# A change to a kernel

A Trainium2 kernel in Tile. Each change is traced through the code before it is run; then its result is given, and at the end why.

## The inputs

From the reference program:

~~~python
kernel_name = 'mk_seq_postln_d1_jaxref_r4_567ec6'
~~~

The reference program's inputs, by name, type and shape:

~~~text
L0_attn_x: float32 [16, 512, 256]
L0_attn_in_proj_w: float32 [1024, 256]
L0_attn_conv_w: float32 [512, 1, 4]
L0_attn_conv_b: float32 [512]
L0_attn_x_proj_w: float32 [48, 512]
L0_attn_dt_proj_w: float32 [512, 16]
L0_attn_dt_proj_b: float32 [512]
L0_attn_A_log: float32 [512, 16]
L0_attn_D: float32 [512]
L0_attn_out_proj_w: float32 [256, 512]
L0_attn_conv_b_w: float32 [512, 1, 4]
L0_attn_conv_b_b: float32 [512]
L0_attn_x_proj_b_w: float32 [48, 512]
L0_attn_dt_proj_b_w: float32 [512, 16]
L0_attn_dt_proj_b_b: float32 [512]
L0_attn_A_b_log: float32 [512, 16]
L0_attn_D_b: float32 [512]
L0_ffn_norm_g: float32 [256]
L0_ffn_norm_b: float32 [256]
L0_ffn_slot_g: float32 [256]
L0_ffn_slot_b: float32 [256]
L0_ffn_scale: float32 [1]
L0_ffn_slot_embeds: float32 [16, 64, 256]
L0_ffn_Wg: float32 [16, 256, 512]
L0_ffn_bg: float32 [16, 512]
L0_ffn_Wu: float32 [16, 256, 512]
L0_ffn_bu: float32 [16, 512]
L0_ffn_Wd: float32 [16, 512, 256]
L0_ffn_bd: float32 [16, 256]
~~~

## The kernel

This version passes the check below.

~~~python
from contextlib import ExitStack
from functools import partial
import concourse.bass as bass
import concourse.tile as tile
from concourse import mybir
from concourse.masks import make_identity
from concourse._compat import with_exitstack
F32 = mybir.dt.float32
AF = mybir.ActivationFunctionType
ALU = mybir.AluOpType
AX = mybir.AxisListType
PSUM = bass.MemoryType.PSUM
DRAM = bass.MemoryType.DRAM
P = 128
L = 512
NL = L // P
DM = 256
NM = DM // P
DI = 512
ND = DI // P
NS = 16
DTR = 16
XB, XC = 32, 64
XW = XC + NS
KW = 4
NE = 16
SL = 64
NSL = NE * SL
NSC = NSL // P
FF = 512
NF = FF // P
EPS = 1e-5
LN_1E12 = 27.631021115928547
HOLD = -1
def row_stats(nc, pool, src, neghalf, tag):
    k = src.shape[1]
    st = pool.tile([P, k, 6], F32, tag=f"{tag}_st", name=f"{tag}_st")
    mv = pool.tile([P, k, 2], F32, tag=f"{tag}_mv", name=f"{tag}_mv")
    rs = pool.tile([P, k], F32, tag=f"{tag}_rs", name=f"{tag}_rs")
    for i in range(k):
        nc.vector.bn_stats(st[:, i, :], src[:, i, :])
        nc.vector.bn_aggr(mv[:, i, :], st[:, i, :])
    nc.gpsimd.tensor_scalar(rs, mv[:, :, 1], EPS, None, ALU.add)
    nc.gpsimd.tensor_tensor(rs, rs, neghalf[:, :k], ALU.pow)
    return mv, rs
def seq_layers(tc, ident, neghalf, a, out):
    nc = tc.nc
    nb = a["x"].shape[0]
    with ExitStack() as ctx:
        drams = ctx.enter_context(tc.tile_pool(name="drams", bufs=1, space=DRAM))
        x1_dram = drams.tile([nb, L, DM], F32, name="x1_dram")
        x2_dram = drams.tile([nb, NM, P, L], F32, name="x2_dram")
        s_dram = drams.tile([nb, NM, P, NSL], F32, name="s_dram")
        e_dram = drams.tile([NE, nb * SL, DM], F32, name="e_dram")
        const = ctx.enter_context(tc.tile_pool(name="m_const", bufs=1))
        p1 = ctx.enter_context(tc.tile_pool(name="m_p1", bufs=1))
        p2 = ctx.enter_context(tc.tile_pool(name="m_p2", bufs=2))
        p3 = ctx.enter_context(tc.tile_pool(name="m_p3", bufs=3))
        dram = ctx.enter_context(tc.tile_pool(name="m_dram", bufs=3, space=DRAM))
        ps = ctx.enter_context(tc.tile_pool(name="m_ps", bufs=3, space=PSUM))
        scan_psum = ctx.enter_context(ExitStack())
        ps_acc = scan_psum.enter_context(tc.tile_pool(name="m_acc", bufs=2, space=PSUM))
        ps_h = scan_psum.enter_context(tc.tile_pool(name="m_h", bufs=3, space=PSUM))
        BANKS = 3
        tail = []
        count = [0]
        def bank(name):
            count[0] += 1
            if tail and count[0] % 8 >= 3:
                return tail[0].tile([P, 512], F32, tag="tps", name=name)
            return ps.tile([P, 512], F32, tag="mps", name=name)
        def load_x(b):
            xt = p2.tile([P, NL, DM], F32, tag="x", name=f"x_{b}")
            nc.sync.dma_start(xt, a["x"][b].rearrange("(c p) d -> p c d", p=P))
            return xt
        xs = {0: load_x(0)}
        outT = const.tile([P, ND, DM], F32, name="outT")
        unit = const.tile([XW, 1], F32, name="unit")
        nc.vector.tensor_copy(unit, ident[:XW, DTR : DTR + 1])
        def channels(src, name):
            t = const.tile([P, src.shape[0] // P], F32, name=name)
            nc.sync.dma_start(t, src.rearrange("(c p) -> p c", p=P))
            return t
        side = []
        for s, m in (("f", ""), ("b", "_b")):
            w = {}
            w["cw"] = const.tile([P, ND, KW], F32, name=f"cw_{s}")
            nc.sync.dma_start(w["cw"], a[f"conv{m}_w"].rearrange("(c p) o j -> p c (o j)", p=P))
            w["cb"] = channels(a[f"conv{m}_b"], f"cb_{s}")
            w["xT"] = const.tile([P, ND, XW], F32, name=f"xpT_{s}")
            src = a[f"x_proj{m}T"].rearrange("(c p) e -> p c e", p=P)
            nc.gpsimd.memset(w["xT"], 0.0)
            nc.sync.dma_start(w["xT"][:, :, :DTR], src[:, :, :DTR])
            nc.sync.dma_start(w["xT"][:, :, XB : XB + NS], src[:, :, DTR : DTR + NS])
            nc.sync.dma_start(w["xT"][:, :, XC:XW], src[:, :, DTR + NS :])
            nc.vector.tensor_scalar(w["xT"][:, :, XC:XW], w["xT"][:, :, XC:XW], 0.5, None, ALU.mult)
            w["dtT"] = const.tile([DTR + 1, DI], F32, name=f"dtT_{s}")
            nc.sync.dma_start(w["dtT"][:DTR, :], a[f"dt_proj{m}T"])
            nc.sync.dma_start(w["dtT"][DTR : DTR + 1, :], a[f"dt_proj{m}_b"].unsqueeze(0))
            w["A"] = const.tile([P, ND, NS], F32, name=f"A_{s}")
            nc.sync.dma_start(w["A"], a[f"A{m}_log"].rearrange("(c p) n -> p c n", p=P))
            nc.scalar.activation(w["A"], w["A"], AF.Exp)
            nc.vector.tensor_scalar(w["A"], w["A"], -1.0, None, ALU.mult)
            w["Ah"] = const.tile([P, ND, NS], F32, name=f"Ah_{s}")
            nc.vector.tensor_scalar(w["Ah"], w["A"], 0.5, None, ALU.mult)
            d = channels(a[f"D{m}"], f"D_{s}")
            w["diagD"] = const.tile([P, ND, P], F32, name=f"diagD_{s}")
            for c in range(ND):
                nc.vector.tensor_scalar(w["diagD"][:, c, :], ident, d[:, c : c + 1], None, ALU.mult)
            side.append(w)
        nc.sync.dma_start(outT, a["out_projT"].rearrange("(c p) o -> p c o", p=P))
        def late(ins):
            return tc.keep_in_program_order(ins)
        def taps(dst, src, w, c, last):
            late(
                nc.scalar.activation(
                    dst, src, AF.Identity, bias=w["cb"][:, c : c + 1], scale=w["cw"][:, c, KW - 1 : KW]
                )
            )
            for j in range(1, KW):
                o = last if j == KW - 1 else dst
                ins = nc.vector.scalar_tensor_tensor(
                    o[:, j:], src[:, : L - j], w["cw"][:, c, KW - 1 - j : KW - j], dst[:, j:], ALU.mult, ALU.add
                )
                if j == 1:
                    late(ins)
        def project(xT, e, name):
            wt = p3.tile([P, NM, P], F32, tag="inw", name=f"w_{name}")
            nc.sync.dma_start(wt, a["in_projT"].rearrange("(k p) e -> p k e", p=P)[:, :, e * P : (e + 1) * P])
            pp = bank(name)
            for k in range(NM):
                nc.tensor.matmul(pp, wt[:, k, :], xT[:, k, :], start=(k == 0), stop=(k == NM - 1))
            return pp
        def prep_forward(b, lo, hi, out):
            xt = xs[b]
            if lo == 0:
                out["xT"] = p1.tile([P, NM, L], F32, tag="xT", name=f"xT_{b}")
                for k in range(NM):
                    yield 1
                    pt = bank(f"ptx_{b}_{k}")
                    for lc in range(NL):
                        nc.tensor.transpose(
                            pt[:, lc * P : (lc + 1) * P], xt[:, lc, k * P : (k + 1) * P], ident
                        )
                    yield HOLD
                    late(nc.scalar.copy(out["xT"][:, k, :], pt))
                out["u"] = p1.tile([P, ND, L], F32, tag="xf", name=f"xf_{b}")
            xT, xf = out["xT"], out["u"]
            for c in range(lo, hi):
                yield 1
                pp = project(xT, c, f"pin_{b}_{c}")
                yield HOLD
                taps(xf[:, c, :], pp, side[0], c, xf[:, c, :])
            if hi == ND:
                yield 0
                late(nc.scalar.activation(xf, xf, AF.Silu))
                yield from project_unit(b, 0, out)
        def turn_back(b, fwd, out):
            xb = p1.tile([P, ND, L], F32, tag="xb", name=f"xb_{b}")
            for c in range(ND):
                yield 1
                pb = bank(f"pb_{b}_{c}")
                taps(pb, fwd["u"][:, c, :], side[1], c, xb[:, c, :])
                nc.scalar.copy(xb[:, c, 0 : KW - 1], pb[:, 0 : KW - 1])
            out["u"] = xb
        def prep_backward(b, fwd, out):
            xb = out["u"]
            res = p1.tile([P, ND, L], F32, tag="res", name=f"res_{b}")
            for c in range(ND):
                yield 1
                pp = project(fwd["xT"], ND + c, f"pres_{b}_{c}")
                yield HOLD
                late(nc.scalar.copy(res[:, c, :], pp))
            yield 0
            late(nc.scalar.activation(xb, xb, AF.Silu))
            with tc.high_priority():
                nc.scalar.activation(res, res, AF.Silu)
            out["res"] = res
            yield from project_unit(b, 1, out)
        def project_unit(b, r, out):
            w = side[r]
            q = f"{b}_{r}"
            yield 1
            px = bank(f"px_{q}")
            for c in range(ND):
                nc.tensor.matmul(
                    px[:XW, :], w["xT"][:, c, :], out["u"][:, c, :], start=(c == 0), stop=(c == ND - 1)
                )
            yield HOLD
            xd = p1.tile([XW, L], F32, tag=f"xd_{r}", name=f"xd_{q}")
            bc = dram.tile([2, NS, L], F32, tag="bc", name=f"bc_{q}")
            if r == 0:
                late(nc.scalar.activation(xd, px[:XW, :], AF.Identity, bias=unit))
            else:
                late(nc.scalar.activation(xd[: XB + NS, :], px[: XB + NS, :], AF.Identity, bias=unit[: XB + NS]))
                nc.scalar.copy(xd[XC:XW, :], px[XC:XW, ::-1])
            nc.sync.dma_start(bc[0], xd[XB : XB + NS, :])
            nc.sync.dma_start(bc[1], xd[XC:XW, :])
            out.update(xd=xd, bc=bc)
        def prep_pair(b, r, p, v):
            w = side[r]
            yield 2
            pzs = []
            for c in (2 * p, 2 * p + 1):
                q = f"{b}_{r}_{c}"
                pz = bank(f"pz_{q}")
                nc.tensor.matmul(
                    pz, w["dtT"][:, c * P : (c + 1) * P], v["xd"][: DTR + 1, :], start=True, stop=True
                )
                pzs.append((c, q, pz))
            yield HOLD
            dts = {}
            for c, q, pz in pzs:
                dts[c] = dt = p2.tile([P, L], F32, tag="dt", name=f"dt_{q}", bufs=4)
                if len(dts) == 1:
                    act = nc.scalar.activation(dt, pz, AF.Softplus)
                    late(act)
                else:
                    with tc.high_priority():
                        nc.scalar.activation(dt, pz, AF.Softplus)
            yield HOLD
            for c, q, pz in pzs:
                dt = dts[c]
                rr = p2.tile([P, L], F32, tag="rr", name=f"rr_{q}", bufs=4)
                if r == 0:
                    edge, o, i = slice(L - 1, L), rr[:, 0 : L - 1][:, ::-1], slice(1, L)
                    ins = [t[:, i][:, ::-1] for t in (dt, pz)]
                else:
                    edge, o, i = slice(0, 1), rr[:, 1:L], slice(0, L - 1)
                    ins = [t[:, i] for t in (dt, pz)]
                nc.gpsimd.memset(rr[:, edge], 0.0)
                late(nc.vector.tensor_tensor_scan(o, ins[0], ins[1], 0.0, ALU.add, ALU.max))
                du = p2.tile([P, L], F32, tag="du", name=f"du_{q}", bufs=4)
                nc.gpsimd.tensor_tensor(du, dt, v["u"][:, c, :], ALU.mult)
                v[c] = (dt, rr, du)
        pending = []
        evictions = []
        def add_up(depth):
            while len(pending) > depth:
                first, unit, last, c, hc, accs, w, u, name, done = pending.pop(0)
                if first:
                    accs[c] = ps_acc.tile([P, L], F32, tag="acc", name=name)
                for j in range(2):
                    late(
                        nc.tensor.matmul(
                            accs[c], ident, hc[:, j, :], start=(first and j == 0), stop=(last and j == 1)
                        )
                    )
                if unit:
                    nc.tensor.matmul(accs[c], w["diagD"][:, c, :], u[:, c, :], start=False, stop=False)
                if last:
                    evictions.append(partial(done, c))
        def evict():
            while evictions:
                evictions.pop(0)()
        def scan_part(b, r, p, v, accs, done, then):
            prep.drain()
            prep.gens += [[1, g] for g in then]
            w = side[r]
            for n in range(0, NS, 2):
                q = f"{b}_{r}_{p}_{n}"
                bs = p3.tile([P, 2, L], F32, tag="bs", name=f"bs_{q}")
                cs = p3.tile([P, 2, L], F32, tag="cs", name=f"cs_{q}", bufs=2)
                for t, rows in ((bs, v["bc"][0, n : n + 2, :]), (cs, v["bc"][1, n : n + 2, :])):
                    nc.sync.dma_start(t, rows.unsqueeze(0).to_broadcast([P, 2, L]))
                for c in (2 * p, 2 * p + 1):
                    dt, rr, du = v[c]
                    db = p3.tile([P, 2, L], F32, tag="db", name=f"db_{q}_{c}")
                    nc.gpsimd.tensor_tensor(db, du.unsqueeze(1).to_broadcast([P, 2, L]), bs, ALU.mult)
                    hg = p3.tile([P, 2, L], F32, tag="hg", name=f"hg_{q}_{c}", bufs=4)
                    for j in range(2):
                        s = slice(n + j, n + j + 1)
                        h = ps_h.tile([P, L], F32, tag="h", name=f"h_{q}_{c}_{j}")
                        nc.scalar.activation(h, dt, AF.Exp, scale=w["A"][:, c, s])
                        th = p3.tile([P, L], F32, tag="th", name=f"th_{q}_{c}_{j}")
                        nc.scalar.activation(th, rr, AF.Tanh, bias=LN_1E12 / 2, scale=w["Ah"][:, c, s])
                        if r == 0:
                            nc.vector.tensor_tensor_scan(h, h, db[:, j, :], 0.0, ALU.mult, ALU.add)
                        else:
                            nc.vector.tensor_tensor_scan(
                                h[:, ::-1], h[:, ::-1], db[:, j, ::-1], 0.0, ALU.mult, ALU.add
                            )
                        nc.vector.scalar_tensor_tensor(hg[:, j, :], th, 1.0, h, ALU.add, ALU.mult)
                    nc.gpsimd.tensor_tensor(hg, hg, cs, ALU.mult)
                    pending.append(
                        (r == n == 0, n == 0, r == 1 and n == NS - 2, c, hg, accs, w, v["u"], f"acc_{q}_{c}", done)
                    )
                    evict()
                    beside_scan()
                    add_up(2)
        class Side:
            def __init__(self):
                self.gens, self.hold, self.need, self.left, self.credit = [], None, 0, 0, 0.0
            def add(self, steps, gen):
                self.gens.append([steps, gen])
            def begin(self, scan_steps):
                self.left, self.credit = scan_steps, 0.0
            def go(self):
                at = count[0]
                mark = next(self.gens[0][1], None)
                if mark == HOLD:
                    self.hold = at if self.hold is None else self.hold
                    return
                self.hold, self.need = None, mark or 0
                if mark is None:
                    self.gens.pop(0)
            def take_up(self):
                if self.hold is not None:
                    self.go()
            def piece(self):
                done = False
                while self.gens and self.hold is None:
                    oldest = min([x.hold for x in sides if x.hold is not None], default=count[0])
                    if count[0] - oldest + self.need > BANKS:
                        break
                    done = True
                    head = self.gens[0]
                    head[0] = max(head[0] - 1, 1)
                    fresh = len(head) == 2
                    if fresh:
                        head.append(True)
                    self.go()
                    if not fresh and (not self.gens or self.gens[0] is head):
                        break
                return done
            def paced_piece(self):
                self.credit = min(self.credit + sum(x[0] for x in self.gens) / max(self.left, 1), 2.0)
                self.left -= 1
                if self.credit >= 1.0 and self.piece():
                    self.credit -= 1.0
            def drain(self):
                while self.gens:
                    for x in sides:
                        x.take_up()
                    self.piece()
        prep, front, back = sides = [Side(), Side(), Side()]
        def beside_scan():
            for x in sides:
                x.take_up()
            prep.piece()
            for x in (front, back) if front.credit > back.credit else (back, front):
                x.paced_piece()
        seT = const.tile([P, NM, NSL], F32, name="seT")
        gain, shift = channels(a["norm_g"], "norm_g"), channels(a["norm_b"], "norm_b")
        biases = {}
        def moe_setup():
            sg, sb = channels(a["slot_g"], "slot_g"), channels(a["slot_b"], "slot_b")
            scale = const.tile([P, 1], F32, name="scale")
            nc.sync.dma_start(scale, a["scale"].unsqueeze(0).to_broadcast([P, 1]))
            for t in (sg, sb):
                nc.vector.tensor_scalar(t, t, scale, None, ALU.mult)
            se = p1.tile([P, NSC, DM], F32, tag="ceo", name="se")
            nc.sync.dma_start(se, a["slot_embeds"].rearrange("e (s) d -> (e s) d").rearrange("(c p) d -> p c d", p=P))
            yield 0
            mv, rs = row_stats(nc, p1, se, neghalf, "se")
            sh = shifts(mv, rs, "se")
            yield 0
            scaled(se, se, sh, rs)
            for k in range(NM):
                for h in range(NSC // 4):
                    yield 1
                    pt = bank(f"pse_{k}_{h}")
                    for j in range(4):
                        nc.tensor.transpose(
                            pt[:, j * P : (j + 1) * P], se[:, h * 4 + j, k * P : (k + 1) * P], ident
                        )
                    yield HOLD
                    nc.scalar.activation(
                        seT[:, k, h * 512 : (h + 1) * 512], pt, AF.Identity, bias=sb[:, k : k + 1], scale=sg[:, k : k + 1]
                    )
            for key in ("bg", "bu"):
                rows = p1.tile([NE * NF, P], F32, tag="et", name=f"{key}_rows", bufs=2)
                nc.sync.dma_start(rows, a[key].rearrange("e (c p) -> (e c) p", p=P))
                yield 1
                pt = bank(f"{key}_ps")
                nc.tensor.transpose(pt[:, : NE * NF], rows, ident[: NE * NF, : NE * NF])
                yield HOLD
                t = const.tile([P, NE * NF], F32, name=f"{key}_cols")
                nc.scalar.copy(t, pt[:, : NE * NF])
                biases[key] = t
        def shifts(mv, rs, tag):
            sh = p2.tile([P, mv.shape[1]], F32, tag=f"{tag}_sh", name=f"{tag}_sh")
            nc.gpsimd.tensor_tensor(sh, mv[:, :, 0], rs, ALU.mult)
            nc.gpsimd.tensor_scalar(sh, sh, -1.0, None, ALU.mult)
            return sh
        def scaled(dst, src, sh, rs):
            for i in range(src.shape[1]):
                ins = nc.scalar.activation(
                    dst[:, i, :], src[:, i, :], AF.Identity, bias=sh[:, i : i + 1], scale=rs[:, i : i + 1]
                )
                if i == 0:
                    late(ins)
        def finish(b, y):
            xt = xs.pop(b)
            for h in range(NL // 2):
                yield 1
                po = bank(f"po_{b}_{h}")
                for i in range(2):
                    lc = 2 * h + i
                    for c in range(ND):
                        nc.tensor.matmul(
                            po[:, i * DM : (i + 1) * DM],
                            y[:, c, lc * P : (lc + 1) * P],
                            outT[:, c, :],
                            start=(c == 0),
                            stop=(c == ND - 1),
                        )
                yield HOLD
                x2 = xt[:, 2 * h : 2 * h + 2, :].rearrange("p c d -> p (c d)")
                late(nc.vector.tensor_tensor(x2, x2, po, ALU.add))
            mv, rs = row_stats(nc, p2, xt, neghalf, "m1")
            sh = shifts(mv, rs, "m1")
            r2 = p2.tile([P, NL], F32, tag="m1_r2", name=f"m1_r2_{b}")
            nc.gpsimd.tensor_tensor(r2, mv[:, :, 1], rs, ALU.mult)
            nc.gpsimd.tensor_tensor(r2, r2, rs, ALU.mult)
            nc.gpsimd.tensor_scalar(r2, r2, EPS, None, ALU.add)
            nc.gpsimd.tensor_tensor(r2, r2, neghalf[:, :NL], ALU.pow)
            yield 0
            scaled(xt, xt, sh, rs)
            nc.scalar.dma_start(x1_dram[b].rearrange("(c p) d -> p c d", p=P), xt)
            yield 0
            xn = p1.tile([P, NL, DM], F32, tag="xn", name=f"xn_{b}")
            for i in range(NL):
                ins = nc.scalar.activation(xn[:, i, :], xt[:, i, :], AF.Identity, scale=r2[:, i : i + 1])
                if i == 0:
                    late(ins)
            x2T = p1.tile([P, NM, L], F32, tag="x2T", name=f"x2T_{b}")
            for k in range(NM):
                yield 1
                pt = bank(f"px2_{b}_{k}")
                for lc in range(NL):
                    nc.tensor.transpose(
                        pt[:, lc * P : (lc + 1) * P], xn[:, lc, k * P : (k + 1) * P], ident
                    )
                yield HOLD
                late(
                    nc.scalar.activation(
                        x2T[:, k, :], pt, AF.Identity, bias=shift[:, k : k + 1], scale=gain[:, k : k + 1]
                    )
                )
            nc.scalar.dma_start(x2_dram[b].rearrange("k p l -> p k l"), x2T)
            yield from dispatch(b, xn, x2T)
        def dispatch(b, xn, x2T):
            for sc in range(NSC):
                i = f"{b}_{sc}"
                yield 1
                pl = bank(f"pl_{i}")
                for k in range(NM):
                    nc.tensor.matmul(
                        pl, seT[:, k, sc * P : (sc + 1) * P], x2T[:, k, :], start=(k == 0), stop=(k == NM - 1)
                    )
                yield HOLD
                nm = p3.tile([P, 1], F32, tag="nm", name=f"nm_{i}")
                late(nc.vector.reduce_max(nm, pl, AX.X, negate=True))
                et = p1.tile([P, L], F32, tag="et", name=f"et_{i}", bufs=2)
                sm = p3.tile([P, 1], F32, tag="sm", name=f"sm_{i}")
                nc.scalar.activation(et, pl, AF.Exp, bias=nm, accum_out=sm)
                nc.vector.reciprocal(sm, sm)
                nc.scalar.activation(et, et, AF.Identity, scale=sm)
                yield 1
                pt = bank(f"pd_{i}")
                for lc in range(NL):
                    nc.tensor.transpose(pt[:, lc * P : (lc + 1) * P], et[:, lc * P : (lc + 1) * P], ident)
                yield HOLD
                if sc % 2 == 0:
                    dis = p1.tile([P, NL, 256], F32, tag="dis", name=f"dis_{i}")
                late(
                    nc.scalar.copy(
                        dis[:, :, (sc % 2) * P : (sc % 2 + 1) * P], pt.rearrange("p (l s) -> p l s", s=P)
                    )
                )
                if sc % 2 == 1:
                    yield 1
                    h = sc // 2
                    pq = bank(f"pq_{i}")
                    for k in range(NM):
                        for lc in range(NL):
                            nc.tensor.matmul(
                                pq[:, k * 256 : (k + 1) * 256],
                                xn[:, lc, k * P : (k + 1) * P],
                                dis[:, lc, :],
                                start=(lc == 0),
                                stop=(lc == NL - 1),
                            )
                    yield HOLD
                    sl = p1.tile([P, NM, 256], F32, tag="sl", name=f"sl_{i}")
                    for k in range(NM):
                        ins = nc.scalar.activation(
                            sl[:, k, :],
                            pq[:, k * 256 : (k + 1) * 256],
                            AF.Identity,
                            bias=shift[:, k : k + 1],
                            scale=gain[:, k : k + 1],
                        )
                        if k == 0:
                            late(ins)
                    nc.scalar.dma_start(s_dram[b, :, :, h * 256 : (h + 1) * 256].rearrange("k p s -> p k s"), sl)
        def experts(g, lo, hi):
            b0, rows = 2 * g, 2 * SL
            needs = []
            for ep in range(lo, hi):
                e0 = 2 * ep
                needs += [("Wg", e0), ("Wg", e0 + 1)]
                for e in (e0, e0 + 1):
                    needs += [("Wu", e), ("Wd", e)]
            got, used = {}, [0]
            def prefetch():
                while len(got) < min(used[0] + 3, len(needs)):
                    key, e = needs[len(got)]
                    t = p2.tile([P, 4 * DM], F32, tag="W", name=f"{key}_{g}_{e}", bufs=3)
                    src = a[key][e]
                    k = src.shape[0] // P
                    t = t.rearrange("p (k f) -> p k f", k=k)
                    nc.sync.dma_start(t, src.rearrange("(k p) f -> p k f", p=P))
                    got[key, e] = t
            def load_slots(ep):
                st = p1.tile([P, NM, 2, 2 * SL], F32, tag="st", name=f"st_{g}_{ep}")
                for k in range(NM):
                    nc.sync.dma_start(
                        st[:, k, :, :],
                        s_dram[b0 : b0 + 2, k, :, ep * 2 * SL : (ep + 1) * 2 * SL].rearrange("b p s -> p b s"),
                    )
                return st
            prefetch()
            st = load_slots(lo)
            yield 0
            eos = []
            def take_out():
                e, po, bd = eos.pop(0)
                eo = p2.tile([P, DM], F32, tag="eo", name=f"eo_{g}_{e}", bufs=1)
                late(nc.vector.tensor_tensor(eo, po[:, :DM], bd, ALU.add))
                nc.sync.dma_start(e_dram[e, b0 * SL : (b0 + 2) * SL, :], eo)
            def up(e, j, st):
                pu = bank(f"pu_{g}_{e}")
                for fc in range(NF):
                    for k in range(NM):
                        nc.tensor.matmul(
                            pu[:, fc * P : (fc + 1) * P],
                            got["Wu", e][:, k, fc * P : (fc + 1) * P],
                            st[:, k, :, j * SL : (j + 1) * SL],
                            start=(k == 0),
                            stop=(k == NM - 1),
                        )
                used[0] += 1
                return pu
            def times(e, ht, pu):
                for fc in range(NF):
                    ins = nc.vector.scalar_tensor_tensor(
                        ht[:, fc, :],
                        pu[:, fc * P : (fc + 1) * P],
                        biases["bu"][:, e * NF + fc : e * NF + fc + 1],
                        ht[:, fc, :],
                        ALU.add,
                        ALU.mult,
                    )
                    if fc == 0:
                        late(ins)
            def down(e, ht):
                bd = p2.tile([P, DM], F32, tag="bd", name=f"bd_{g}_{e}", bufs=1)
                nc.sync.dma_start(bd, a["bd"][e : e + 1, :].to_broadcast([P, DM]))
                po = bank(f"peo_{g}_{e}")
                for fc in range(NF):
                    nc.tensor.matmul(
                        po[:, :DM], ht[:, fc, :], got["Wd", e][:, fc, :], start=(fc == 0), stop=(fc == NF - 1)
                    )
                used[0] += 1
                eos.append((e, po, bd))
            for ep in range(lo, hi):
                e0 = 2 * ep
                yield 2
                pgs = []
                for j in range(2):
                    e = e0 + j
                    pg = bank(f"pg_{g}_{e}")
                    for fc in range(NF):
                        for k in range(NM):
                            nc.tensor.matmul(
                                pg[:, fc * P : (fc + 1) * P],
                                got["Wg", e][:, k, fc * P : (fc + 1) * P],
                                st[:, k, :, j * SL : (j + 1) * SL],
                                start=(k == 0),
                                stop=(k == NM - 1),
                            )
                    pgs.append(pg)
                used[0] += 2
                yield HOLD
                prefetch()
                hts = []
                for j, pg in enumerate(pgs):
                    e = e0 + j
                    ht = p2.tile([P, NF, rows], F32, tag="ht", name=f"ht_{g}_{e}")
                    for fc in range(NF):
                        args = (ht[:, fc, :], pg[:, fc * P : (fc + 1) * P], AF.Gelu)
                        col = biases["bg"][:, e * NF + fc : e * NF + fc + 1]
                        if j == fc == 0:
                            late(nc.scalar.activation(*args, bias=col))
                        else:
                            with tc.high_priority():
                                nc.scalar.activation(*args, bias=col)
                    hts.append(ht)
                for j in range(2):
                    yield 1
                    pu = up(e0 + j, j, st)
                    if j == 1 and ep + 1 < hi:
                        st = load_slots(ep + 1)
                    yield HOLD
                    prefetch()
                    times(e0 + j, hts[j], pu)
                    yield 1
                    down(e0 + j, hts[j])
                    yield HOLD
                    prefetch()
                    take_out()
        def combine(b):
            eo = p1.tile([P, NSC, DM + 1], F32, tag="ceo", name=f"ceo_{b}")
            nc.gpsimd.memset(eo[:, :, DM : DM + 1], 1.0)
            own = e_dram[:, b * SL : (b + 1) * SL, :]
            for j in range(2):
                nc.sync.dma_start(
                    eo[j * SL : (j + 1) * SL, :, :DM],
                    own.rearrange("(c j) s o -> j s c o", j=2)[j],
                )
            x1 = p1.tile([P, NL, DM], F32, tag="cx1", name=f"cx1_{b}")
            nc.sync.dma_start(x1, x1_dram[b].rearrange("(c p) d -> p c d", p=P))
            def load_x2(lc):
                t = p2.tile([P, NM, P], F32, tag="cx2", name=f"cx2_{b}_{lc}")
                nc.sync.dma_start(t, x2_dram[b, :, :, lc * P : (lc + 1) * P].rearrange("k p l -> p k l"))
                return t
            x2 = load_x2(0)
            yield 0
            prev = []
            def take_in():
                lc, po = prev.pop()
                sm = p3.tile([P, 1], F32, tag="csm", name=f"csm_{b}_{lc}")
                late(nc.vector.reciprocal(sm, po[:, DM : DM + 1]))
                nc.vector.scalar_tensor_tensor(
                    x1[:, lc, :], po[:, :DM], sm, x1[:, lc, :], ALU.mult, ALU.add
                )
            for lc in range(NL):
                i = f"{b}_{lc}"
                yield 2
                cls = []
                for h in range(2):
                    cl = bank(f"cl_{i}_{h}")
                    for k in range(NM):
                        nc.tensor.matmul(
                            cl,
                            x2[:, k, :],
                            seT[:, k, h * 512 : (h + 1) * 512],
                            start=(k == 0),
                            stop=(k == NM - 1),
                        )
                    cls.append(cl)
                if lc + 1 < NL:
                    x2 = load_x2(lc + 1)
                yield HOLD
                nm = p3.tile([P, 3], F32, tag="cnm", name=f"cnm_{i}")
                late(nc.vector.reduce_max(nm[:, 0:1], cls[0], AX.X))
                nc.vector.reduce_max(nm[:, 1:2], cls[1], AX.X)
                nc.vector.reduce_max(nm[:, 2:3], nm[:, 0:2], AX.X, negate=True)
                cm = p1.tile([P, NSL], F32, tag="cm", name=f"cm_{i}")
                for h in range(2):
                    nc.scalar.activation(cm[:, h * 512 : (h + 1) * 512], cls[h], AF.Exp, bias=nm[:, 2:3])
                yield 2
                pts = []
                for h in range(NSC // 4):
                    pt = bank(f"ctp_{i}_{h}")
                    for j in range(4):
                        sc = h * 4 + j
                        nc.tensor.transpose(pt[:, j * P : (j + 1) * P], cm[:, sc * P : (sc + 1) * P], ident)
                    pts.append(pt)
                yield HOLD
                ct = p1.tile([P, NSC, P], F32, tag="ct", name=f"ct_{i}")
                for h, pt in enumerate(pts):
                    ins = nc.scalar.copy(ct[:, 4 * h : 4 * h + 4, :], pt.rearrange("p (c n) -> p c n", n=P))
                    if h == 0:
                        late(ins)
                yield 1
                po = bank(f"cpo_{i}")
                for sc in range(NSC):
                    nc.tensor.matmul(
                        po[:, : DM + 1], ct[:, sc, :], eo[:, sc, :], start=(sc == 0), stop=(sc == NSC - 1)
                    )
                prev.append((lc, po))
                yield HOLD
                take_in()
            mv, rs = row_stats(nc, p2, x1, neghalf, "c1")
            sh = shifts(mv, rs, "c1")
            yield 0
            scaled(x1, x1, sh, rs)
            nc.scalar.dma_start(out[b].rearrange("(c p) d -> p c d", p=P), x1)
        FINISH, COMBINE, PAIR = 26, 13, 5
        fwd = {}
        for gen in (prep_forward(0, 0, ND, fwd), prep_pair(0, 0, 0, fwd)):
            prep.add(1, gen)
        prep.drain()
        front.add(8, moe_setup())
        for b in range(nb):
            bwd, nxt, accs = {}, {}, {}
            if b >= 3 and b % 2 == 1:
                g = (b - 3) // 2
                back.add(8 * PAIR, experts(g, 0, 8))
                back.add(COMBINE, combine(2 * g))
                back.add(COMBINE, combine(2 * g + 1))
            front.begin(64)
            back.begin(128 if b % 2 == 1 and b + 1 < nb else 64)
            def gate(c, b=b, accs=accs, bwd=bwd):
                y = bwd["res"]
                late(nc.vector.tensor_tensor(y[:, c, :], y[:, c, :], accs[c], ALU.mult))
                if c == ND - 1:
                    front.add(FINISH, finish(b, y))
                    front.credit = 2.0
            scan_part(
                b, 0, 0, fwd, accs, None, [turn_back(b, fwd, bwd), prep_backward(b, fwd, bwd), prep_pair(b, 1, 0, bwd)]
            )
            scan_part(b, 1, 0, bwd, accs, gate, [prep_pair(b, 0, 1, fwd)])
            then = [prep_pair(b, 1, 1, bwd)]
            if b + 1 < nb:
                xs[b + 1] = load_x(b + 1)
                then.append(prep_forward(b + 1, 0, 2, nxt))
            scan_part(b, 0, 1, fwd, accs, None, then)
            then = [prep_forward(b + 1, 2, ND, nxt), prep_pair(b + 1, 0, 0, nxt)] if b + 1 < nb else []
            scan_part(b, 1, 1, bwd, accs, gate, then)
            front.drain()
            if b % 2 == 0:
                back.drain()
            fwd = nxt
        add_up(0)
        evict()
        scan_psum.close()
        tail.append(ctx.enter_context(tc.tile_pool(name="t_ps", bufs=5, space=PSUM)))
        BANKS = 8
        back.drain()
        front.drain()
        g = nb // 2 - 1
        for gen in (experts(g, 0, 8), combine(2 * g), combine(2 * g + 1)):
            back.add(1, gen)
        back.drain()
@with_exitstack
def seq_postln_kernel(ctx: ExitStack, tc: tile.TileContext, a, out):
    nc = tc.nc
    const = ctx.enter_context(tc.tile_pool(name="const", bufs=1))
    ident = const.tile([P, P], F32, name="ident")
    make_identity(nc, ident)
    neghalf = const.tile([P, NSC], F32, name="neghalf")
    nc.gpsimd.memset(neghalf, -0.5)
    seq_layers(tc, ident, neghalf, a, out)
_ATTN = [
    "x", "conv_w", "conv_b", "dt_proj_b", "A_log", "D",
    "conv_b_w", "conv_b_b", "dt_proj_b_b", "A_b_log", "D_b",
]
_ATTN_T = ["in_proj", "x_proj", "dt_proj", "out_proj", "x_proj_b", "dt_proj_b"]
_FFN = [
    "norm_g", "norm_b", "slot_g", "slot_b", "scale", "slot_embeds", "Wg", "bg", "Wu", "bu", "Wd", "bd",
]
def kernel(**inputs):
    import numpy as _np
    import concourse.bacc as _bacc
    from concourse.bass_utils import run_bass_kernel_spmd as _run
    given = {k: inputs[f"L0_attn_{k}"] for k in _ATTN}
    given |= {f"{k}T": _np.asarray(inputs[f"L0_attn_{k}_w"]).T for k in _ATTN_T}
    given |= {k: inputs[f"L0_ffn_{k}"] for k in _FFN}
    nc = _bacc.Bacc("TRN2", target_bir_lowering=False, num_devices=1)
    arrays, args = {}, {}
    for name, v in given.items():
        v = _np.ascontiguousarray(v)
        arrays[f"in_{name}_dram"] = v
        args[name] = nc.dram_tensor(
            f"in_{name}_dram", v.shape, mybir.dt.from_np(v.dtype), kind="ExternalInput"
        ).ap()
    shape = given["x"].shape
    out = nc.dram_tensor("out_0_dram", shape, F32, kind="ExternalOutput").ap()
    with tile.TileContext(nc) as tc:
        seq_postln_kernel(tc, args, out)
    r = _run(nc, [arrays], core_ids=[0])
    return r.results[0]["out_0_dram"]
~~~

## The check

Each version is built for the chip and then run in the instruction-level simulator with its race detector on. The run must end, and the outputs must be finite and agree with the reference within bounds. A version can fail by a data race, a semaphore race, a deadlock, NaN or inf, wrong values, a read of memory that it has not written, or a refusal by the build. The simulator fills memory that was never written with NaN and refuses most reads of bytes that still belong to an earlier tile. Tile gives a tile its slot at its first write; tiles of one tag take their slots in the order in which the code first writes them, while other ready work may be reordered; a deadlock over slots is found when the kernel is built.

## Change 1, to the kernel above

~~~diff
--- before.py
+++ after.py
@@ -6,6 +6,7 @@
 from concourse.masks import make_identity
 from concourse._compat import with_exitstack
 F32 = mybir.dt.float32
+BF16 = mybir.dt.bfloat16
 AF = mybir.ActivationFunctionType
 ALU = mybir.AluOpType
 AX = mybir.AxisListType
@@ -75,6 +76,8 @@
             return xt
         xs = {0: load_x(0)}
         outT = const.tile([P, ND, DM], F32, name="outT")
+        zeros = const.tile([P, L], BF16, name="zeros")
+        nc.vector.memset(zeros, 0.0)
         unit = const.tile([XW, 1], F32, name="unit")
         nc.vector.tensor_copy(unit, ident[:XW, DTR : DTR + 1])
         def channels(src, name):
@@ -124,11 +127,15 @@
                 )
                 if j == 1:
                     late(ins)
-        def project(xT, e, name):
-            wt = p3.tile([P, NM, P], F32, tag="inw", name=f"w_{name}")
+        def project(xT, e, name, turned=False):
+            wt = p2.tile([P, NM, P], F32, tag="inw", name=f"w_{name}")
             nc.sync.dma_start(wt, a["in_projT"].rearrange("(k p) e -> p k e", p=P)[:, :, e * P : (e + 1) * P])
             pp = bank(name)
-            for k in range(NM):
+            for lc in range(NL if turned else 0):
+                s = slice(lc * P, (lc + 1) * P)
+                for k in range(NM):
+                    nc.tensor.matmul(pp[:, s], xT[:, k, s], wt[:, k, :], start=(k == 0), stop=(k == NM - 1))
+            for k in range(0 if turned else NM):
                 nc.tensor.matmul(pp, wt[:, k, :], xT[:, k, :], start=(k == 0), stop=(k == NM - 1))
             return pp
         def prep_forward(b, lo, hi, out):
@@ -168,7 +175,7 @@
             res = p1.tile([P, ND, L], F32, tag="res", name=f"res_{b}")
             for c in range(ND):
                 yield 1
-                pp = project(fwd["xT"], ND + c, f"pres_{b}_{c}")
+                pp = project(fwd["xT"], ND + c, f"pres_{b}_{c}", turned=True)
                 yield HOLD
                 late(nc.scalar.copy(res[:, c, :], pp))
             yield 0
@@ -240,14 +247,24 @@
                 first, unit, last, c, hc, accs, w, u, name, done = pending.pop(0)
                 if first:
                     accs[c] = ps_acc.tile([P, L], F32, tag="acc", name=name)
+                    late(nc.tensor.matmul(accs[c], zeros[:, :P], zeros, start=True, stop=False))
                 for j in range(2):
-                    late(
-                        nc.tensor.matmul(
-                            accs[c], ident, hc[:, j, :], start=(first and j == 0), stop=(last and j == 1)
+                    for lc in range(NL):
+                        s = slice(lc * P, (lc + 1) * P)
+                        ins = nc.tensor.matmul(
+                            accs[c][:, s],
+                            hc[:, j, s],
+                            ident,
+                            is_transpose=True,
+                            start=False,
+                            stop=(last and j == 1 and lc == NL - 1),
                         )
-                    )
+                        if j == lc == 0:
+                            late(ins)
                 if unit:
-                    nc.tensor.matmul(accs[c], w["diagD"][:, c, :], u[:, c, :], start=False, stop=False)
+                    for lc in range(NL):
+                        s = slice(lc * P, (lc + 1) * P)
+                        nc.tensor.matmul(accs[c][:, s], u[:, c, s], w["diagD"][:, c, :], start=False, stop=False)
                 if last:
                     evictions.append(partial(done, c))
         def evict():
@@ -324,7 +341,7 @@
                         break
                 return done
             def paced_piece(self):
-                self.credit = min(self.credit + sum(x[0] for x in self.gens) / max(self.left, 1), 2.0)
+                self.credit = min(self.credit + sum(x[0] for x in self.gens) / max(self.left, 1), 4.0)
                 self.left -= 1
                 if self.credit >= 1.0 and self.piece():
                     self.credit -= 1.0
@@ -369,7 +386,7 @@
                         seT[:, k, h * 512 : (h + 1) * 512], pt, AF.Identity, bias=sb[:, k : k + 1], scale=sg[:, k : k + 1]
                     )
             for key in ("bg", "bu"):
-                rows = p1.tile([NE * NF, P], F32, tag="et", name=f"{key}_rows", bufs=2)
+                rows = p1.tile([NE * NF, P], F32, tag="et", name=f"{key}_rows")
                 nc.sync.dma_start(rows, a[key].rearrange("e (c p) -> (e c) p", p=P))
                 yield 1
                 pt = bank(f"{key}_ps")
@@ -393,14 +410,25 @@
         def finish(b, y):
             xt = xs.pop(b)
             for h in range(NL // 2):
+                yts = []
+                for lc in (2 * h, 2 * h + 1):
+                    yield 1
+                    pt = bank(f"pyt_{b}_{lc}")
+                    for c in range(ND):
+                        nc.tensor.transpose(
+                            pt[:, c * P : (c + 1) * P], y[:, c, lc * P : (lc + 1) * P], ident
+                        )
+                    yield HOLD
+                    yt = p2.tile([P, L], F32, tag="yt", name=f"yt_{b}_{lc}")
+                    late(nc.scalar.copy(yt, pt))
+                    yts.append(yt)
                 yield 1
                 po = bank(f"po_{b}_{h}")
-                for i in range(2):
-                    lc = 2 * h + i
+                for i, yt in enumerate(yts):
                     for c in range(ND):
                         nc.tensor.matmul(
                             po[:, i * DM : (i + 1) * DM],
-                            y[:, c, lc * P : (lc + 1) * P],
+                            yt[:, c * P : (c + 1) * P],
                             outT[:, c, :],
                             start=(c == 0),
                             stop=(c == ND - 1),
@@ -452,7 +480,7 @@
                 yield HOLD
                 nm = p3.tile([P, 1], F32, tag="nm", name=f"nm_{i}")
                 late(nc.vector.reduce_max(nm, pl, AX.X, negate=True))
-                et = p1.tile([P, L], F32, tag="et", name=f"et_{i}", bufs=2)
+                et = p1.tile([P, L], F32, tag="et", name=f"et_{i}")
                 sm = p3.tile([P, 1], F32, tag="sm", name=f"sm_{i}")
                 nc.scalar.activation(et, pl, AF.Exp, bias=nm, accum_out=sm)
                 nc.vector.reciprocal(sm, sm)
@@ -658,28 +686,32 @@
                 late(nc.vector.reduce_max(nm[:, 0:1], cls[0], AX.X))
                 nc.vector.reduce_max(nm[:, 1:2], cls[1], AX.X)
                 nc.vector.reduce_max(nm[:, 2:3], nm[:, 0:2], AX.X, negate=True)
-                cm = p1.tile([P, NSL], F32, tag="cm", name=f"cm_{i}")
-                for h in range(2):
-                    nc.scalar.activation(cm[:, h * 512 : (h + 1) * 512], cls[h], AF.Exp, bias=nm[:, 2:3])
+                cms = [p3.tile([P, 512], F32, tag="cm", name=f"cm_{i}_{h}") for h in range(2)]
+                for cm, cl in zip(cms, cls):
+                    nc.scalar.activation(cm, cl, AF.Exp, bias=nm[:, 2:3])
                 yield 2
                 pts = []
                 for h in range(NSC // 4):
                     pt = bank(f"ctp_{i}_{h}")
                     for j in range(4):
-                        sc = h * 4 + j
-                        nc.tensor.transpose(pt[:, j * P : (j + 1) * P], cm[:, sc * P : (sc + 1) * P], ident)
+                        s = slice(j * P, (j + 1) * P)
+                        nc.tensor.transpose(pt[:, s], cms[h][:, s], ident)
                     pts.append(pt)
                 yield HOLD
-                ct = p1.tile([P, NSC, P], F32, tag="ct", name=f"ct_{i}")
+                cts = [p3.tile([P, 512], F32, tag="cm", name=f"ct_{i}_{h}") for h in range(2)]
                 for h, pt in enumerate(pts):
-                    ins = nc.scalar.copy(ct[:, 4 * h : 4 * h + 4, :], pt.rearrange("p (c n) -> p c n", n=P))
+                    ins = nc.scalar.copy(cts[h], pt)
                     if h == 0:
                         late(ins)
                 yield 1
                 po = bank(f"cpo_{i}")
                 for sc in range(NSC):
                     nc.tensor.matmul(
-                        po[:, : DM + 1], ct[:, sc, :], eo[:, sc, :], start=(sc == 0), stop=(sc == NSC - 1)
+                        po[:, : DM + 1],
+                        cts[sc // 4][:, sc % 4 * P : (sc % 4 + 1) * P],
+                        eo[:, sc, :],
+                        start=(sc == 0),
+                        stop=(sc == NSC - 1),
                     )
                 prev.append((lc, po))
                 yield HOLD
@@ -689,7 +721,7 @@
             yield 0
             scaled(x1, x1, sh, rs)
             nc.scalar.dma_start(out[b].rearrange("(c p) d -> p c d", p=P), x1)
-        FINISH, COMBINE, PAIR = 26, 13, 5
+        FINISH, COMBINE, PAIR = 30, 13, 5
         fwd = {}
         for gen in (prep_forward(0, 0, ND, fwd), prep_pair(0, 0, 0, fwd)):
             prep.add(1, gen)
@@ -709,7 +741,7 @@
                 late(nc.vector.tensor_tensor(y[:, c, :], y[:, c, :], accs[c], ALU.mult))
                 if c == ND - 1:
                     front.add(FINISH, finish(b, y))
-                    front.credit = 2.0
+                    front.credit = 4.0
             scan_part(
                 b, 0, 0, fwd, accs, None, [turn_back(b, fwd, bwd), prep_backward(b, fwd, bwd), prep_pair(b, 1, 0, bwd)]
             )
~~~

### Trace

1. Hunks in order.
- `BF16` and `zeros` [128, 512] bf16 in `const`, with one vector memset.
- `project` gets `turned`; tag `inw` goes from 3 slots to 2; `pres` is projected transposed.
- `add_up`: a zero matmul opens the bank, then per j four `is_transpose` matmuls with `start=False`; the `diagD` matmul is split in four with operands swapped.
- Credit cap and `front.credit` go from 2.0 to 4.0; `FINISH` from 26 to 30.
- Tag `et` goes from 2 slots to 1 (`rows` and `et`).
- `finish`: two transpose pieces per h, with a `yt` copy (tag `yt`, 2 slots), before each `po`.
- `combine`: `cm` and `ct` become [128, 512] halves in tag `cm`, 3 slots.

2. Space per partition: zeros +1 KiB, inw −1 KiB, yt +4 KiB, et −2 KiB, cm/ct 8 KiB to 6 KiB. The net is zero. The PSUM pools stay at 3 + 2 + 3 = 8 banks.

3. Layout. `matmul(accs[c][:, s], hc[:, j, s], ident)` gives hc-block transposed: position on partitions, channel in columns, block lc at columns lc·128. `u[:, c, s]` against `diagD` gives the same layout scaled by D. Turned `project` gives `xT[:, k, s].T @ wt[:, k, :]`, again position by channel. `gate` multiplies like with like. `finish` transposes `y[:, c, lc*P : ...]` to channel by position and puts it at `c * P`; `po` contracts channels with `outT[:, c, :]`. The algebra agrees with the old form.

4. Written bits. Can four column slices share a bank? In the turned `project`, `start` for slice 1 clears the bank's bits, but slice 0 is finished by then, since k is the inner loop; its data stays. In `add_up`, only the zero matmul has `start=True`; it covers all 512 columns and sets every bit, so the later writes add. The Trainium skill's PSUM page says a transpose of 1- or 2-byte elements never accumulates; `hc` and `ident` are F32, so that warning does not reach these. The page's wording leaves 4-byte transposes under the ordinary rule, though it does not state the add outright. `zeros` is memset before any use; both operands of that matmul are bf16.

5. `combine`: the cms take slots 0 and 1, `cts[0]` slot 2, and `cts[1]` slot 0, freed by the `ctp` transposes of `cms[0]`, which come earlier in the code. The next lc comes after `cpo` in the code. No cycle here. `et` with one slot: each `et` is last read by the `pd` transposes, which precede the next `et` write within the same generator.

6. `finish` reads `y`, which is `bwd["res"]`: tag `res` in `p1`, one slot. The next block's `res` is first written by `late(nc.scalar.copy(res[:, c, :], pp))` in `prep_backward`. Question: are all reads of the old `res` written in the code before that copy? Formerly two pieces held every read; now four transpose pieces do, with a `po` piece in between.

7. When `finish` starts. At the end of `scan_part(b,1,1)` the entries for c=2 and c=3 of n=14 remain pending, because `add_up(2)` keeps two. In `scan_part(b+1,0,0)`, iteration 1 pops c=2; iteration 2 evicts gate(2) and pops c=3; iteration 3 evicts gate(3), which adds `finish(b)` with credit 4.0. Take b=0: `front.drain()` has emptied the setup and back is empty.

8. The side schedule from there. `prep.gens` is turn_back, prep_backward, prep_pair.
- Iteration 1: turn_back c=0. Iteration 2: c=1.
- Iteration 3: prep does c=2; front does its fresh step and pyt_0, then HOLD.
- Iteration 4: `take_up` traces the yt_0 copy; prep does turn_back c=3, the generator ends, and `piece` continues into prep_backward: fresh step, then pres_0 and HOLD. Front: count minus oldest is 1, need 1, sum 2 ≤ 3, so pyt_1 and HOLD.
- Iteration 5: `take_up` goes through prep first: the copy into res[:, 0, :] of block 1, the first write of the new `res`. Then the yt_1 copy. prep: pres_1. front: po_0.
- Iteration 6: copy of pres_1 into res; addition of po_0; prep: pres_2; front: pyt_2.
- Iteration 7: copy of pres_2; yt_2 copy; pres_3; pyt_3.

9. Does the raised credit help? No: front already gets one piece in each of iterations 3 to 7 (credit 4 falls to 3, refills by about 30/62, and so on). A piece is one segment, so pyt_2 cannot be earlier than iteration 6. In the old code, po_0 was in iteration 3 and po_1 in iteration 4, ahead of the copy in iteration 5 by a single iteration.

10. Consequence. The new `res` needs the only slot, which the old `res` gives up after all its readers, pyt_2 and pyt_3 among them. Can those transposes overtake? They need a bank of tag `mps`, 3 slots, with tiles first written in code order: pres_0, pyt_1, pres_1, po_0, pres_2, pyt_2. The banks of pres_0, pres_1 and pres_2 are each emptied only by a copy into the new `res`. Once pyt_1 and po_0 are released, those three fill all three banks and pyt_2 has none. The cycle is: res copy, old res release, pyt_2, bank, res copy.

11. Does reordering break it? Even if the yt_1 copy went before the res copy, the three pres banks still stand before pyt_2. If `late` binds the scalar engine's order, the cycle closes earlier: the yt_1 copy stands behind the res copy. The body of `keep_in_program_order` is not printed, but the result does not depend on it. The `BANKS` check counts only from the oldest held tile on, and here copies already traced no longer count, so it does not see this.

12. Weighing. Layout, space and bits appear sound; some risk remains that the builder refuses an accumulating transpose. The slot cycle over `res` arises in block 1, on every schedule, from the order of first writes. The forecast is a deadlock over slots found when the kernel is built.

Verdict before the run: it deadlocks (chance of passing: 7 in 100).

### Result

The version deadlocked.

~~~text
DeadlockException: Deadlock detected!
Tile x_2_3347 (needed by I-3348, InstDMACopy from kernel.py::75) is waiting for a slot of tag 'x' of pool 'm_p2' (bufs=2); all of that tag's slots are held by x_0_94, x_1_1245.
Tile Wd_0_0_6988 (needed by I-6989, InstDMACopy from kernel.py::542) is waiting for a slot of tag 'W' of pool 'm_p2' (bufs=3); all of that tag's slots are held by Wg_0_0_6700, Wg_0_1_6702, Wu_0_0_6704.
Tile bd_0_1_7225 (needed by I-7226, InstDMACopy from kernel.py::588) is waiting for a slot of tag 'bd' of pool 'm_p2' (bufs=1); all of that tag's slots are held by bd_0_0_7068.
Tile ceo_1_11264 (needed by I-11265, InstMemset from kernel.py::644) is waiting for a slot of tag 'ceo' of pool 'm_p1' (bufs=1); all of that tag's slots are held by ceo_0_10277.
Tile rr_1_0_2_2934 (needed by I-2935, InstMemset from kernel.py::238) is waiting for a slot of tag 'rr' of pool 'm_p2' (bufs=4); all of that tag's slots are held by rr_1_0_0_1968, rr_1_0_1_1973, rr_1_1_0_2715, rr_1_1_1_2720.
Tile res_1_2364 (needed by I-2415, InstTensorCopy from kernel.py::180) is waiting for a slot of tag 'res' of pool 'm_p1' (bufs=1); all of that tag's slots are held by res_0_349.
Tile po_0_0_2429 (needed by I-2430, InstMatmult from kernel.py::429) is waiting for a slot of tag 'mps' of pool 'm_ps' (bufs=3); all of that tag's slots are held by pres_1_0_2367, pres_1_1_2420, pyt_0_1_2376.
Tile w_pin_2_0_3533 (needed by I-3534, InstDMACopy from kernel.py::132) is waiting for a slot of tag 'inw' of pool 'm_p2' (bufs=2); all of that tag's slots are held by w_pres_1_2_2464, w_pres_1_3_2511.
Tile hg_1_0_0_6_0_2494 (needed by I-2500, InstTensorScalarPtr from kernel.py::300) is waiting for a slot of tag 'hg' of pool 'm_p3' (bufs=4); all of that tag's slots are held by hg_1_0_0_2_0_2300, hg_1_0_0_2_1_2342, hg_1_0_0_4_0_2401, hg_1_0_0_4_1_2448.
[cut]
~~~

## Trying a fix

Steps 8 and 10 found it: `res_1_2364` waits for `res_0_349`, while `pres_1_0_2367`, `pres_1_1_2420` and `pyt_0_1_2376` hold all three `mps` banks before `po_0_0_2429`. The new `res` must be written after every `pyt` reader; a second 8 KiB slot scarcely fits.

~~~diff
--- before.py
+++ after.py
@@ -171,6 +171,10 @@
                 nc.scalar.copy(xb[:, c, 0 : KW - 1], pb[:, 0 : KW - 1])
             out["u"] = xb
-        def prep_backward(b, fwd, out):
+        def prep_backward(b, out):
             xb = out["u"]
+            yield 0
+            late(nc.scalar.activation(xb, xb, AF.Silu))
+            yield from project_unit(b, 1, out)
+        def prep_res(b, fwd, out):
             res = p1.tile([P, ND, L], F32, tag="res", name=f"res_{b}")
             for c in range(ND):
@@ -180,9 +184,6 @@
                 late(nc.scalar.copy(res[:, c, :], pp))
             yield 0
-            late(nc.scalar.activation(xb, xb, AF.Silu))
-            with tc.high_priority():
-                nc.scalar.activation(res, res, AF.Silu)
+            late(nc.scalar.activation(res, res, AF.Silu))
             out["res"] = res
-            yield from project_unit(b, 1, out)
         def project_unit(b, r, out):
             w = side[r]
@@ -744,7 +745,7 @@
                     front.credit = 4.0
             scan_part(
-                b, 0, 0, fwd, accs, None, [turn_back(b, fwd, bwd), prep_backward(b, fwd, bwd), prep_pair(b, 1, 0, bwd)]
+                b, 0, 0, fwd, accs, None, [turn_back(b, fwd, bwd), prep_backward(b, bwd), prep_pair(b, 1, 0, bwd)]
             )
-            scan_part(b, 1, 0, bwd, accs, gate, [prep_pair(b, 0, 1, fwd)])
+            scan_part(b, 1, 0, bwd, accs, gate, [prep_res(b, fwd, bwd), prep_pair(b, 0, 1, fwd)])
             then = [prep_pair(b, 1, 1, bwd)]
             if b + 1 < nb:
~~~

The first `res` copy moves to iteration 2 of the second scan part, about ten iterations after `pyt_3`, even beside the experts. The gates still come after `prep.drain()` has finished `res`, and `xT` is replaced only in the third part. Finish's eight pieces up to `xn` precede `load_x(b + 1)`. Space is unchanged. What remains is the untried accumulating F32 transpose and a slot order hidden elsewhere; neither seems likely to fail. Chance of passing: 80 in 100.

The patched version passed the check.

The run passes: with the `res` copies in the second scan part the ring is gone, though the patched version was not run on a chip. The patch cures the fault. It gives up projecting `res` in the first scan part and the `tc.high_priority()` on its Silu, now wrapped in `late`; no run tested that swap alone. The margin of about ten iterations is a hand count, and no explicit dependence guards it.

## Why change 1 failed

The rule comes from the message: a tile waits until its tag has a free slot. Tag `res` has `bufs=1`, so the next block's first copy needs every read of `y` in `finish` to be over. Before the change, `po_0` and `po_1` were the only pieces of `finish` that read `y`, traced in iterations 3 and 4, ahead of the copy in iteration 5; that protected the same lines.

On a chip. The build stops while the instructions are being ordered, so no program exists and nothing reaches a chip.

The trace in hindsight. Steps 6 to 8 decided it and hold: the single `res` slot, the four new readers, and the hand schedule. The order of the printed ids bears the schedule out.

Of the two closings offered, the message fits the earlier one, in step 11: `po_0_0_2429` is already refused a bank, so step 10's third `pres` bank was not reached. That closing likely rests on the unprinted body of `keep_in_program_order`, as step 11 allowed; the deadlock itself does not, since step 10's ring closes without it.

Step 12's doubt that the builder might refuse an accumulating transpose is settled for the check: the patched version keeps those lines, and it was built and gave values within bounds.

To carry over. When a change adds pieces that read a one-slot tile in one generator while another generator writes that tag's next tile, trace both by iteration and see whether the last old read comes before the first new write in the code. If it comes later, the scheduler may still place it first, so that order alone is no fault. It deadlocks when something the old read needs waits for the new write, as here: the banks in front of the read can be emptied only by that write, or by work held behind it.
